# A change to a kernel

A Trainium2 kernel in Tile for eight cores. Each change is traced through the code before it is run; then its result is given, and at the end why.

## The inputs

From the reference program:

~~~python
kernel_name = 'mk_cond_resid_d2_seqx_r4_3406df'
~~~

The reference program's inputs, by name, type and shape, before any split over the cores:

~~~text
x: bfloat16 [8, 256, 512]
cond_2048: bfloat16 [8, 512]
L0_cond_W_emb: bfloat16 [512, 1024]
L0_cond_b_emb: bfloat16 [1024]
L0_cond_g_norm: bfloat16 [512]
L0_cond_W_qkv: bfloat16 [512, 1536]
L0_cond_g_q: bfloat16 [32]
L0_cond_g_k: bfloat16 [32]
L0_cond_W_out: bfloat16 [512, 512]
L1_cond_Wq: bfloat16 [16, 256, 16]
L1_cond_Wk: bfloat16 [16, 256, 16]
L1_cond_Wv: bfloat16 [16, 256, 16]
L1_cond_Wo: bfloat16 [256, 256]
~~~

## The kernel

This version passes the check below.

~~~python
from contextlib import ExitStack
from concourse import bass, mybir
from concourse.libnrt import (
    PhysicalAddress,
    get_dma_mask_from_physical,
    logical_to_physical_core_id,
)
BF = mybir.dt.bfloat16
F32 = mybir.dt.float32
ACT = mybir.ActivationFunctionType
OP = mybir.AluOpType
AX = mybir.AxisListType
ET = mybir.EngineType
CORES = 8
def input_shard_spec():
    b8 = ("core_a", "core_b", "hbm")
    return {"x": (b8, None, None), "L0_cond_W_emb": (None, b8), "L0_cond_b_emb": (b8,)}
def kernel(tc, ins, outs):
    nc = tc.nc
    out = outs[0]
    x, cond = ins["x"], ins["cond_2048"]
    with ExitStack() as st:
        P = st.enter_context(tc.sbuf_pool(name="sb", bufs=1))
        W = st.enter_context(tc.sbuf_pool(name="work", bufs=3))
        PS = st.enter_context(tc.psum_pool(name="ps", bufs=1))
        PQ = [tc.psum_pool(name=f"pq{i}", bufs=1, side=("left", "right")[i]) for i in range(2)]
        pqs = [p.__enter__() for p in PQ]
        PB = []
        def proj(c):
            return pqs[c // 2].tile([128, 512], F32, name=f"proj{c}", tag=f"proj{c}", bufs=1)
        def pair(dtype=F32):
            n = 512 if dtype == F32 else 1024
            return PS.tile([128, n], dtype, name="pair", tag="pair", bufs=2)
        def av(dtype=F32):
            return PS.tile([128, 512 if dtype == F32 else 1024], dtype, name="av", tag="av", bufs=1)
        def mix(dtype=F32):
            n = 512 if dtype == F32 else 1024
            return PS.tile([128, n], dtype, name="mix", tag="mix", bufs=1)
        every = P.tile([128, CORES, 1024], BF, name="every")
        osb = P.tile([128, 2, 2, 256], BF, name="osb")
        nc.scalar.preload_act_table_set("natural_log_exp_and_others")
        xs = P.tile([128, 2, 512], BF, name="xs")
        gn = P.tile([6, 128], BF, name="gn")
        cond8 = P.tile([8, 512], BF, name="cond8")
        brow = P.tile([1, 128], BF, name="brow")
        hrow = P.tile([1, 512], BF, name="hrow")
        wemb = P.tile([128, 4, 128], BF, name="wemb")
        wqkv = P.tile([128, 4, 1536], BF, name="wqkv")
        wout = P.tile([128, 4, 512], BF, name="wout")
        w1 = P.tile([128, 2, 64], BF, name="w1")
        wo = P.tile([16, 16, 256], BF, name="wo")
        hbc = P.tile([128, 512], BF, name="hbc")
        ident = P.tile([128, 128], BF, name="ident")
        warm = P.tile([128, 512], BF, name="warm")
        eps = P.tile([128, 1], F32, name="eps")
        hsel = P.tile([128, 4], BF, name="hsel")
        ident32 = P.tile([8, 8], F32, name="ident32")
        ones = P.tile([1, 128], BF, name="ones")
        fine1 = P.tile([128, 1], BF, name="fine1")
        ggfine = P.tile([128, 1], BF, name="ggfine")
        ggsq = P.tile([128, 1], F32, name="ggsq")
        hfine = P.tile([128, 1], F32, name="hfine")
        norm16 = P.tile([16, 512], BF, name="norm16")
        norms = P.tile([16, 2], F32, name="norms")
        small = P.tile([16, 1], BF, name="small")
        verdict = P.tile([1, 1], mybir.dt.int32, name="verdict")
        v = P.tile([128, 2, 16, 33], BF, name="v")
        v1 = P.tile([128, 4, 17], BF, name="v1")
        qa = P.tile([128, 512], BF, name="qa")
        ka = P.tile([128, 512], BF, name="ka")
        ssq = P.tile([128, 2], F32, name="ssq")
        rstd = P.tile([128, 2], F32, name="rstd")
        lns = P.tile([128, 2], F32, name="lns")
        xn = P.tile([128, 2, 512], BF, name="xn")
        xT = P.tile([128, 4, 256], BF, name="xT")
        xm = P.tile([128, 4, 256], BF, name="xm")
        cc = P.tile([128, 6], F32, name="cc")
        embT = P.tile([128, 4, 8], BF, name="embT")
        mine = P.tile([8, 128], F32, name="mine")
        modr = P.tile([8, 128], F32, name="modr")
        gg = P.tile([128, 1], F32, name="gg")
        mod = P.tile([128, 8], F32, name="mod")
        amul = P.tile([128, 4], F32, name="amul")
        nbm = P.tile([128, 1], F32, name="nbm")
        b = P.tile([128, 512], F32, name="b")
        hmax = P.tile([128, 1], F32, name="hmax")
        b1 = P.tile([128, 512], BF, name="b1")
        b2 = P.tile([128, 512], BF, name="b2")
        r1 = P.tile([128, 512], F32, name="r1")
        woe = P.tile([16, 256], BF, name="woe")
        acc = P.tile([16, 8, 256], F32, name="acc")
        wq = ins["L0_cond_W_qkv"][:, :].rearrange("(c p) n -> p c n", p=128)
        def load_qk(i, hf):
            s = slice(i * 512 + hf * 256, i * 512 + hf * 256 + 256)
            return nc.sync.dma_start(out=wqkv[:, :, s], in_=wq[:, :, s])
        qk = P.tile([128, 4, 512], BF, name="qk")
        o = P.tile([128, 4, 2, 128], BF, name="o")
        live = {}
        def project(c, halves=(0, 1), ks=(0, 1, 2, 3)):
            if ("pq", c) not in live:
                live["pq", c] = av() if c == 3 else proj(c)
            pq = live["pq", c]
            for i in halves:
                for k in ks:
                    nc.tensor.matmul(pq[:, i * 256:(i + 1) * 256],
                                     wqkv[:, k, i * 512 + c * 128:i * 512 + (c + 1) * 128], xm[:, k, :],
                                     start=(k == 0), stop=(k == 3))
        def evacuate(c):
            raw = live["raw", c] = W.tile([128, 512], F32, name="raw", bufs=4)
            nc.vector.tensor_copy(raw[:], live["pq", c][:])
        def square(c):
            sq = live["sq", c] = W.tile([128, 512], BF, name="sq")
            if c >= 2:
                nc.gpsimd.tensor_tensor(sq[:], live["raw", c][:], live["raw", c][:], OP.mult)
            else:
                nc.scalar.activation(sq[:], live["raw" if c else "pq", c][:], ACT.Square)
        def stats(*cs):
            n = len(cs)
            pss = proj(3) if cs[0] < 2 else av()
            for i, c in enumerate(cs):
                for t in range(4):
                    d = i * 16 + t * 4
                    nc.tensor.matmul(pss[:, d:d + 4], live["sq", c][:, t * 128:(t + 1) * 128], hsel[:], start=True, stop=True)
            rs = W.tile([128, 16 * n], F32, name=f"rs{n}")
            nc.scalar.activation(rs[:], pss[:, 0:16 * n], ACT.Ln, bias=eps[:])
            live["rs", cs[0]] = cs, rs
        def rsqrt(c0):
            cs, rs = live["rs", c0]
            n = len(cs)
            rb = W.tile([128, n, 4, 4, 1], BF, name=f"rb{n}")
            nc.scalar.activation(rb[:].rearrange("p c t h o -> p (c t h o)"), rs[:], ACT.Exp, scale=-0.5)
            for i, c in enumerate(cs):
                live["hl", c] = (rb[:, i],)
        def spread(c):
            pr = live["pr", c] = pair()
            for t in range(4):
                for n, part in enumerate(live["hl", c]):
                    for h in range(4):
                        nc.tensor.matmul(pr[32 * h:32 * h + 32, t * 128:(t + 1) * 128],
                                         part[:, t, h, :].broadcast_to([128, 32]), ident[:],
                                         start=True, stop=True)
        def normalize(c):
            raw, pr = live["raw", c], live["pr", c]
            nc.vector.scalar_tensor_tensor(qk[:, c, 0:256], raw[:, 0:256], gg[:], pr[:, 0:256], OP.mult, OP.mult)
            nc.vector.tensor_tensor(qk[:, c, 256:512], raw[:, 256:512], pr[:, 256:512], OP.mult)
        def values(t, ks):
            if ks[0] == 0:
                live["pv", t] = pair() if t else mix()
            pv = live["pv", t]
            for k in ks:
                nc.tensor.matmul(pv[:], xm[:, k, t * 128:(t + 1) * 128], wqkv[:, k, 1024:1536],
                                 start=(k == 0), stop=(k == 3))
        def keep_values(t):
            nc.vector.tensor_copy(v[:, t, :, 0:32], live["pv", t][:].rearrange("p (h d) -> p h d", d=32))
        def scores(c, p, at, pre=()):
            S = big(at)
            Sv = S[:].rearrange("p (i j q) -> p i j q", i=2, j=2)
            for j in range(2):
                for i in range(2):
                    r = 2 * p + i
                    rr = slice(32 * r, 32 * r + 32)
                    nc.tensor.matmul(Sv[:, i, j, :], qk[rr, c, 256 + j * 128:256 + (j + 1) * 128], qk[rr, c, 0:256],
                                     start=True, stop=True)
            for c0 in pre:
                stats(c0)
            E = W.tile([128, 2, 2, 256], BF, name="E", bufs=7)
            nc.scalar.activation(E[:].rearrange("p i j q -> p (i j q)"), S[:], ACT.Exp, scale=32.0 ** -0.5)
            live["E", c, p] = E
        def weigh(c, p):
            E = live["E", c, p]
            if c == 3:
                live["o", c, p] = av() if p else pair()
            elif p == 0:
                live["o", c, 0] = live["o", c, 1] = pair() if c == 1 else av()
            pov = live["o", c, p][:, 0:264].rearrange("p (t h d) -> p t h d", t=2, h=4)
            for i in range(2):
                r = 2 * p + i
                for t in range(2):
                    for j in range(2):
                        nc.tensor.matmul(pov[:, t, r, :], E[:, i, j, t * 128:(t + 1) * 128], v[:, j, 4 * c + r, :],
                                         start=(j == 0), stop=(j == 1))
        def mean(c, lo, hi):
            n = hi - lo
            pov = live["o", c, lo // 2][:, 0:264].rearrange("p (t h d) -> p t h d", t=2, h=4)
            rz = W.tile([128, 2, n, 1], F32, name=f"rz{n}")
            nc.vector.reciprocal(rz[:], pov[:, :, lo:hi, 32:33])
            nc.vector.tensor_tensor(o[:, c, :, 32 * lo:32 * hi].rearrange("p t (h d) -> p t h d", h=n), pov[:, :, lo:hi, 0:32],
                                    rz[:].broadcast_to([128, 2, n, 32]), OP.mult)
        OG = P.tile([128, 4, 320], BF, name="OG")
        def turn_mm(c):
            pt = live["pt", c] = mix()
            for t in range(2):
                nc.tensor.matmul(pt[:, t * 128:(t + 1) * 128], o[:, c, t, :], ident[:], start=True, stop=True)
            if c < 3:
                for t in range(2):
                    nc.tensor.matmul(pt[:, 256:320], o[:, c, t, :], w1[:, t, :], start=(t == 0), stop=(t == 1))
        def turn_out(c):
            n = 320 if c < 3 else 256
            (nc.scalar.copy if c else nc.vector.tensor_copy)(OG[:, c, 0:n], live["pt", c][:, 0:n])
        def turn(c):
            turn_mm(c)
            turn_out(c)
        def compress(c):
            pg = pair()
            for t in range(2):
                nc.tensor.matmul(pg[:, 0:64], o[:, c, t, :], w1[:, t, :], start=(t == 0), stop=(t == 1))
            nc.vector.tensor_copy(OG[:, c, 256:320], pg[:, 0:64])
        def out_start(*halves):
            if 0 in halves:
                live["y"] = [pair(), pair()]
            for h in halves:
                nc.tensor.matmul(live["y"][h][:], ident[:], xs[:, :, h * 256:h * 256 + 256], start=True, stop=False)
        def out_project(c, halves=(0, 1)):
            for h in halves:
                for t in range(2):
                    nc.tensor.matmul(live["y"][h][:, t * 256:(t + 1) * 256], OG[:, c, t * 128:(t + 1) * 128],
                                     wout[:, c, h * 256:h * 256 + 256], start=False, stop=False)
        with tc.manual_schedule(engines={ET.PE, ET.Activation, ET.DVE, ET.Pool, ET.SP}):
            nc.sync.dma_start(out=xs[:, 0, :], in_=x[0, 0:128, :])
            nc.scalar.dma_start(out=xs[:, 1, :], in_=x[0, 128:256, :])
            nc.sync.dma_start(out=cond8[:], in_=cond[:, :])
            nc.scalar.dma_start(out=brow[:], in_=ins["L0_cond_b_emb"][:].rearrange("(o n) -> o n", o=1))
            nc.sync.dma_start(out=wemb[:], in_=ins["L0_cond_W_emb"][:, :].rearrange("(p k) n -> p k n", k=4))
            nc.scalar.dma_start(out=gn[0:4, :], in_=ins["L0_cond_g_norm"][:].rearrange("(c p) -> c p", p=128))
            for i in range(2):
                load_qk(i, 0)
            for i, n in enumerate(("L0_cond_g_q", "L0_cond_g_k")):
                nc.gpsimd.dma_start(out=gn[4 + i:5 + i, :].rearrange("o (r d) -> o r d", d=32),
                                    in_=ins[n][:].rearrange("(o r d) -> o r d", o=1, r=1).broadcast_to([1, 4, 32]))
            nc.gpsimd.memset(ident[:], 0.0)
            nc.gpsimd.affine_select(out=ident[:], in_=ident[:], compare_op=OP.not_equal, fill=1.0,
                                    base=0, pattern=[[-1, 128]], channel_multiplier=1)
            nc.gpsimd.memset(w1[:], 0.0)
            me = nc.gpsimd.partition_id()
            nc.gpsimd.dma_start(out=hrow[:], in_=cond[bass.ds(me, 1), :])
            nc.vector.memset(warm[:], 0.0)
            nc.vector.memset(ones[:], 1.0)
            nc.vector.memset(fine1[:], 1.0)
            nc.vector.memset(eps[:], 1e-6)
            nc.vector.memset(hsel[:], 0.0)
            for r in range(4):
                nc.vector.memset(hsel[32 * r:32 * r + 32, r:r + 1], 1.0 / 32)
            nc.vector.memset(v[:, :, :, 32:33], 1.0)
            nc.vector.memset(v1[:, :, 16:17], 1.0)
            nc.vector.memset(qa[:], 1.0)
            nc.vector.memset(ka[:], 0.0)
            nc.vector.tensor_copy(ident32[:], ident[0:8, 0:8])
            pw = proj(0)
            def keep(n, cols=512):
                for _ in range(n):
                    nc.tensor.matmul(pw[:, 0:cols], warm[:, 0:128], warm[:, 0:cols], start=True, stop=True)
            keep(5)
            keep(1, 256)
            junk = [W.tile([128, 512], BF, name=f"junk{t}") for t in range(2)]
            nc.scalar.activation(junk[0][:], xs[:, 0, :], ACT.Square, accum_out=ssq[:, 0:1])
            nc.scalar.activation(junk[1][:], xs[:, 1, :], ACT.Square, accum_out=ssq[:, 1:2])
            pc = mix(BF)
            for k in range(4):
                nc.tensor.transpose(pc[:, k * 8:(k + 1) * 8], cond8[:, k::4], ident[0:8, 0:8])
            nc.vector.tensor_copy(embT[:].rearrange("p k b -> p (k b)"), pc[:, 0:32])
            keep(1, 256)
            nc.scalar.activation(lns[:], ssq[:], ACT.Ln, scale=1.0 / 512, bias=eps[:])
            nc.scalar.activation(rstd[:], lns[:], ACT.Exp, scale=-0.5)
            for t in range(2):
                nc.vector.tensor_scalar(xn[:, t, :], xs[:, t, :], rstd[:, t:t + 1], None, OP.mult)
            pm = av()
            nc.tensor.matmul(pm[0:8, 0:128], ones[:, 0:8], brow[:], start=True, stop=False)
            for k in range(4):
                nc.tensor.matmul(pm[0:8, 0:128], embT[:, k, :], wemb[:, k, :], start=False, stop=(k == 3))
            nc.scalar.copy(mine[:], pm[0:8, 0:128])
            with tc.collective(replica_groups=[list(range(CORES))], shared_outs=[modr[:]], sems=1) as ca:
                inc = ca.remote_dma_broadcast_einops(modr[:], mine[:], remote_sem=ca.sems[0], rearrange="R S n -> S R n")
                sent = ca.last_trigger
                ca.wait_inc(ca.sems[0], inc, acquire=[modr[:]])
            lv = load_qk(0, 1)
            tc.add_manual_dep(lv.ins, sent.ins.name,
                              mybir.DependencyInfo(mybir.DependencyClass.Sync, mybir.DependencyReason.DATA),
                              reason="the exchange goes first")
            load_qk(1, 1)
            nc.sync.dma_start(out=wqkv[:, :, 1024:1536], in_=wq[:, :, 1024:1536])
            for i, n in enumerate("qkv"):
                at = (0, 32, 48)[i]
                nc.sync.dma_start(out=w1[:, :, at:at + 16], in_=ins["L1_cond_W" + n][1, :, :].rearrange("(c p) n -> p c n", p=128))
            nc.sync.dma_start(out=wout[:], in_=ins["L0_cond_W_out"][:, :].rearrange("(c p) n -> p c n", p=128))
            nc.sync.dma_start(out=wo[:], in_=ins["L1_cond_Wo"][:, :].rearrange("(g d) n -> d g n", d=16))
            keep(1)
            pn = mix(BF)
            nc.tensor.transpose(pn[:, 0:6], gn[:], ident[0:6, 0:6])
            keep(1, 256)
            pts = []
            for h in range(2):
                pt = pair(BF)
                pts.append(pt)
                for i in range(2):
                    c = 2 * h + i
                    for t in range(2):
                        nc.tensor.transpose(pt[:, i * 256 + t * 128:i * 256 + (t + 1) * 128], xn[:, t, c * 128:(c + 1) * 128], ident[:])
            nc.vector.tensor_copy(cc[:], pn[:, 0:6])
            nc.vector.tensor_tensor(gg[:], cc[:, 4:5], cc[:, 5:6], OP.mult)
            nc.vector.tensor_copy(xT[:, 0:2, :].rearrange("p c q -> p (c q)"), pts[0][:, 0:512])
            nc.scalar.copy(xT[:, 2:4, :].rearrange("p c q -> p (c q)"), pts[1][:, 0:512])
            pm = av()
            nc.tensor.matmul(pm[:, 0:8], modr[:], ident32[:], start=True, stop=True)
            nc.vector.tensor_copy(mod[:], pm[:, 0:8])
            nc.vector.scalar_tensor_tensor(amul[:], pm[:, 0:4], 1.0, cc[:, 0:4], OP.add, OP.mult)
            ph = pair()
            nc.tensor.matmul(ph[:], ones[:], hrow[:], start=True, stop=True)
            for c in range(4):
                if c == 2:
                    nc.scalar.activation(xm[:, c, :], xT[:, c, :], ACT.Identity, scale=amul[:, c:c + 1], bias=mod[:, 4 + c:5 + c])
                else:
                    nc.vector.tensor_scalar(xm[:, c, :], xT[:, c, :], amul[:, c:c + 1], mod[:, 4 + c:5 + c], OP.mult, OP.add)
            nc.scalar.copy(hbc[:], ph[:])
            def open_big():
                i = len(PB)
                PQ[i].__exit__(None, None, None)
                ctx = tc.psum_pool(name=f"pb{i}", bufs=1, side=("left", "right")[i], reuse_waits="tile")
                PB.append(st.enter_context(ctx) if i else (ctx, ctx.__enter__()))
            def big(i):
                return (PB[1] if i else PB[0][1]).tile([128, 1024], F32, name=f"big{i}", tag=f"big{i}", bufs=1)
            project(0)
            square(0)
            evacuate(0)
            project(1)
            evacuate(1)
            stats(0)
            rsqrt(0)
            square(1)
            nc.gpsimd.tensor_scalar(b[:], hbc[:], 1.0, 1e30, OP.subtract, OP.mult)
            nc.gpsimd.tensor_copy(ka[32:33, :], b[32:33, :])
            nc.gpsimd.tensor_copy(b1[64:128, :], b[64:128, :])
            nc.gpsimd.tensor_tensor(ka[64:65, :], b[64:65, :], b1[64:65, :], OP.subtract)
            project(2, (0,))
            project(2, (1,), (0, 1))
            spread(0)
            normalize(0)
            project(2, (1,), (2, 3))
            evacuate(2)
            square(2)
            project(3, (0,))
            stats(1)
            rsqrt(1)
            project(3, (1,), (0, 1))
            open_big()
            scores(0, 0, 0)
            project(3, (1,), (2, 3))
            evacuate(3)
            square(3)
            nc.gpsimd.tensor_tensor(r1[96:97, :], b[96:97, :], b1[96:97, :], OP.subtract)
            for c in range(4):
                at = slice(c * 128, (c + 1) * 128)
                nc.gpsimd.tensor_tensor(wout[:, c, at], wout[:, c, at], ident[:], OP.add)
            nc.gpsimd.tensor_copy(b2[96:97, :], r1[96:97, :])
            nc.gpsimd.tensor_tensor(ka[96:97, :], r1[96:97, :], b2[96:97, :], OP.subtract)
            nc.gpsimd.tensor_tensor(acc[:], wo[:, 0:8, :], wo[:, 8:16, :], OP.add)
            nc.gpsimd.tensor_tensor(acc[:, 0:4], acc[:, 0:4], acc[:, 4:8], OP.add)
            nc.gpsimd.tensor_tensor(acc[:, 0:2], acc[:, 0:2], acc[:, 2:4], OP.add)
            nc.gpsimd.tensor_tensor(woe[:], acc[:, 0], acc[:, 1], OP.add)
            spread(1)
            normalize(1)
            nc.vector.tensor_reduce(hmax[:], hbc[:], AX.X, OP.max)
            open_big()
            scores(0, 1, 1)
            values(0, (0, 1))
            stats(2)
            rsqrt(2)
            values(0, (2,))
            scores(1, 0, 0)
            values(0, (3,))
            keep_values(0)
            scores(1, 1, 1, pre=(3,))
            rsqrt(3)
            spread(2)
            normalize(2)
            values(1, (0, 1, 2, 3))
            keep_values(1)
            scores(2, 0, 0)
            spread(3)
            normalize(3)
            scores(2, 1, 1)
            weigh(0, 0)
            weigh(0, 1)
            mean(0, 0, 4)
            nc.vector.tensor_scalar(nbm[:], hmax[:], 1.0, -1e30, OP.subtract, OP.mult)
            nc.vector.tensor_tensor(ggsq[:], gg[:], gg[:], OP.mult)
            nc.vector.tensor_scalar(hfine[:], nbm[:], 0.0, None, OP.not_equal)
            nc.vector.scalar_tensor_tensor(ggfine[:], ggsq[:], 144.0, hfine[:], OP.is_lt, OP.mult)
            weigh(1, 0)
            weigh(1, 1)
            scores(3, 0, 0)
            mean(1, 0, 4)
            turn(0)
            weigh(2, 0)
            scores(3, 1, 1)
            weigh(2, 1)
            mean(2, 0, 4)
            PB[0][0].__exit__(None, None, None)
            PC = st.enter_context(tc.psum_pool(name="pc", bufs=1, reuse_waits="tile"))
            SA, SB = (PC.tile([128, 512], F32, name=n, tag=n, bufs=1) for n in ("sa", "sb"))
            S1 = big(1)
            banks = [(SA[:, 0:256], SB[:, 0:256]), (S1[:, 0:256], S1[:, 512:768])]
            def p1_add(halves, lhs, rhs, start, stop):
                for h in halves:
                    for i in range(2):
                        at = 64 * h + 32 * i
                        m = 32 if i else 16
                        nc.tensor.matmul(banks[h][i][at:at + m, :], lhs[:, 32 * i:32 * i + m], rhs[:, h * 256:h * 256 + 256],
                                         start=start, stop=stop)
            for t in range(2):
                p1_add((0,), w1[:, t, :], xs[:, t, :], t == 0, False)
            turn(1)
            weigh(3, 0)
            mean(3, 0, 2)
            p1_add((0,), OG[:, 0, 256:320], wout[:, 0, :], False, False)
            weigh(3, 1)
            mean(3, 2, 4)
            turn(2)
            for t in range(2):
                p1_add((1,), w1[:, t, :], xs[:, t, :], t == 0, False)
            p1_add((1,), OG[:, 0, 256:320], wout[:, 0, :], False, False)
            p1_add((0, 1), OG[:, 1, 256:320], wout[:, 1, :], False, False)
            compress(3)
            for c in (2, 3):
                p1_add((0, 1), OG[:, c, 256:320], wout[:, c, :], False, c == 3)
            def put_q(h):
                nc.scalar.activation(qa[0:16, h * 256:h * 256 + 256], banks[h][0][64 * h:64 * h + 16, :], ACT.Copy, scale=0.25)
            def put_k(h):
                nc.vector.tensor_tensor(ka[0:16, h * 256:h * 256 + 256], banks[h][1][64 * h + 32:64 * h + 48, :],
                                        hbc[0:16, h * 256:h * 256 + 256], OP.mult)
            E1 = [P.tile([128, 4, 256], BF, name=f"E1_{h}") for h in range(2)]
            hn = [P.tile([128, 2, 16], BF, name=f"hn{h}") for h in range(2)]
            hT = [P.tile([16, 256], BF, name=f"hT{h}") for h in range(2)]
            rz1 = [P.tile([128, 2, 1], F32, name=f"rz1_{h}") for h in range(2)]
            def scores1(h, S, ks):
                n = len(ks)
                for i, k in enumerate(ks):
                    nc.tensor.matmul(S[:, i * 256:(i + 1) * 256], ka[0:97, k * 128:(k + 1) * 128],
                                     qa[0:97, h * 256:h * 256 + 256], start=True, stop=True)
                nc.scalar.activation(E1[h][:, ks[0]:ks[0] + n, :].rearrange("p k q -> p (k q)"), S[:, 0:n * 256], ACT.Exp, bias=nbm[:])
            def norm(i, t):
                nc.vector.scalar_tensor_tensor(norm16[:], t[0:16, :], 1.0, t[0:16, :], OP.mult, OP.mult,
                                               accum_out=norms[:, i:i + 1])
            def weigh_norms():
                nc.vector.tensor_scalar(small[:], norms[:, 0:1], 1e18, None, OP.is_lt)
                nc.vector.scalar_tensor_tensor(small[:], norms[:, 1:2], 1e18, small[:], OP.is_lt, OP.mult)
            def judge():
                pf = SA
                nc.tensor.matmul(pf[0:1, 0:1], small[:], fine1[0:16, :], start=True, stop=False)
                nc.tensor.matmul(pf[0:1, 0:1], ggfine[:], fine1[:], start=False, stop=True)
                nc.vector.tensor_copy(verdict[:], pf[0:1, 0:1])
            def weigh1(h):
                po1 = av()
                po1v = po1[:, 0:34].rearrange("p (a d) -> p a d", d=17)
                for a in range(2):
                    for k in range(4):
                        nc.tensor.matmul(po1v[:, a, :], E1[h][:, k, a * 128:(a + 1) * 128], v1[:, k, :],
                                         start=(k == 0), stop=(k == 3))
                nc.vector.reciprocal(rz1[h][:], po1v[:, :, 16:17])
                nc.vector.tensor_tensor(hn[h][:], po1v[:, :, 0:16], rz1[h][:].broadcast_to([128, 2, 16]), OP.mult)
            def turn1(h, then=None):
                pht = mix(BF)
                for a in range(2):
                    nc.tensor.transpose(pht[0:16, a * 128:(a + 1) * 128], hn[h][:, a, :], ident[:])
                if then:
                    then()
                nc.vector.tensor_tensor(hT[h][:], pht[0:16, 0:256], hbc[0:16, h * 256:h * 256 + 256], OP.mult)
            def finish1(h):
                for e in range(2):
                    nc.tensor.matmul(live["y"][h][:, e * 256:(e + 1) * 256], woe[:, e * 128:(e + 1) * 128], hT[h][:],
                                     start=False, stop=(e == 1))
                (nc.vector.tensor_copy if h else nc.scalar.copy)(osb[:, h].rearrange("p c s -> p (c s)"), live["y"][h][:])
            vT = P.tile([64, 512], BF, name="vT")
            def put_v(h):
                (nc.vector.tensor_copy if h else nc.scalar.copy)(vT[32:64, h * 256:h * 256 + 256],
                                                                 banks[h][1][64 * h + 32:64 * h + 64, :])
            def turn_v():
                pv = av(BF)
                for a in range(4):
                    nc.tensor.transpose(pv[:, a * 32:(a + 1) * 32], vT[32:64, a * 128:(a + 1) * 128], ident[32:64, 32:64])
                nc.vector.tensor_copy(v1[:, :, 0:16], pv[:, 0:128].rearrange("p (a d) -> p a d", d=32)[:, :, 16:32])
            put_q(0)
            put_k(0)
            put_q(1)
            put_v(0)
            put_k(1)
            put_v(1)
            turn_mm(3)
            scores1(0, SA, (0, 1))
            out_start(0)
            scores1(0, SB, (2, 3))
            turn_out(3)
            norm(0, ka)
            out_project(0, (0,))
            turn_v()
            norm(1, qa)
            weigh_norms()
            out_project(1, (0,))
            out_project(2, (0,))
            weigh1(0)
            scores1(1, S1, (0, 1, 2, 3))
            turn1(0, judge)
            out_project(3, (0,))
            finish1(0)
            weigh1(1)
            out_start(1)
            out_project(0, (1,))
            turn1(1)
            for c in (1, 2, 3):
                out_project(c, (1,))
            finish1(1)
            good = nc.values_load(verdict[:], engines=[ET.PE, ET.Activation, ET.DVE, ET.Pool, ET.SP])
        with tc.If(good != 144, preferred_fallthrough_block=False):
            for c in range(4):
                for r in range(4):
                    rr = slice(32 * r, 32 * r + 32)
                    for t in range(2):
                        sp = mix()
                        nc.tensor.matmul(sp[:, 0:256], qk[rr, c, t * 128:(t + 1) * 128], qk[rr, c, 256:512], start=True, stop=True)
                        nm = W.tile([128, 1], F32, name="nm")
                        nc.vector.tensor_reduce(nm[:], sp[:, 0:256], AX.X, OP.max)
                        nc.vector.tensor_scalar(nm[:], nm[:], -(32.0 ** -0.5), None, OP.mult)
                        e0 = W.tile([128, 256], BF, name="e0")
                        nc.scalar.activation(e0[:], sp[:, 0:256], ACT.Exp, scale=32.0 ** -0.5, bias=nm[:])
                        pe = av()
                        for j in range(2):
                            nc.tensor.matmul(pe[:, j * 128:(j + 1) * 128], e0[:, j * 128:(j + 1) * 128], ident[:], start=True, stop=True)
                        eT = W.tile([128, 256], BF, name="eT")
                        nc.vector.tensor_copy(eT[:], pe[:, 0:256])
                        po = mix()
                        for j in range(2):
                            nc.tensor.matmul(po[:, 0:33], eT[:, j * 128:(j + 1) * 128], v[:, j, 4 * c + r, :], start=(j == 0), stop=(j == 1))
                        rz = W.tile([128, 1], F32, name="rzs")
                        nc.vector.reciprocal(rz[:], po[:, 32:33])
                        nc.vector.tensor_scalar(o[:, c, t, rr], po[:, 0:32], rz[:], None, OP.mult)
                pt = mix()
                for t in range(2):
                    nc.tensor.matmul(pt[:, t * 128:(t + 1) * 128], o[:, c, t, :], ident[:], start=True, stop=True)
                nc.vector.tensor_copy(OG[:, c, 0:256], pt[:, 0:256])
            y0f = P.tile([128, 2, 512], F32, name="y0f")
            y0 = P.tile([128, 2, 512], BF, name="y0")
            for t in range(2):
                py = pair()
                nc.tensor.matmul(py[:], ident[:], xs[:, t, :], start=True, stop=False)
                for c in range(4):
                    nc.tensor.matmul(py[:], OG[:, c, t * 128:(t + 1) * 128], wout[:, c, :], start=False, stop=(c == 3))
                nc.vector.tensor_copy(y0f[:, t, :], py[:])
                nc.scalar.copy(y0[:, t, :], py[:])
            pq1 = mix()
            for t in range(2):
                nc.tensor.matmul(pq1[0:48, :], w1[:, t, 0:48], y0[:, t, :], start=(t == 0), stop=(t == 1))
            nc.scalar.activation(qa[0:16, :], pq1[0:16, :], ACT.Copy, scale=0.25)
            nc.vector.tensor_tensor(ka[0:16, :], pq1[32:48, :], hbc[0:16, :], OP.mult)
            pv1 = av()
            for a in range(4):
                for t in range(2):
                    nc.tensor.matmul(pv1[:, a * 16:(a + 1) * 16], y0[:, t, a * 128:(a + 1) * 128], w1[:, t, 48:64],
                                     start=(t == 0), stop=(t == 1))
            nc.vector.tensor_copy(v1[:, :, 0:16], pv1[:, 0:64].rearrange("p (a d) -> p a d", d=16))
            hT1 = P.tile([16, 512], BF, name="hT1")
            for a in range(4):
                aa = slice(a * 128, (a + 1) * 128)
                sp = mix()
                nc.tensor.matmul(sp[:], qa[0:97, aa], ka[0:97, :], start=True, stop=True)
                nm = W.tile([128, 1], F32, name="nm")
                nc.vector.tensor_reduce(nm[:], sp[:], AX.X, OP.max, negate=True)
                e1 = W.tile([128, 512], BF, name="e1")
                nc.scalar.activation(e1[:], sp[:], ACT.Exp, bias=nm[:])
                pe = av()
                for k in range(4):
                    nc.tensor.matmul(pe[:, k * 128:(k + 1) * 128], e1[:, k * 128:(k + 1) * 128], ident[:], start=True, stop=True)
                eT1 = W.tile([128, 512], BF, name="eT1")
                nc.vector.tensor_copy(eT1[:], pe[:])
                po = mix()
                for k in range(4):
                    nc.tensor.matmul(po[:, 0:17], eT1[:, k * 128:(k + 1) * 128], v1[:, k, :], start=(k == 0), stop=(k == 3))
                rz = W.tile([128, 1], F32, name="rzs")
                nc.vector.reciprocal(rz[:], po[:, 16:17])
                hs = W.tile([128, 16], BF, name="hs")
                nc.vector.tensor_scalar(hs[:], po[:, 0:16], rz[:], None, OP.mult)
                pt = mix(BF)
                nc.tensor.transpose(pt[0:16, 0:128], hs[:], ident[:])
                nc.vector.tensor_tensor(hT1[:, aa], pt[0:16, 0:128], hbc[0:16, aa], OP.mult)
            for e in range(2):
                po = pair()
                nc.tensor.matmul(po[:], woe[:, e * 128:(e + 1) * 128], hT1[:], start=True, stop=True)
                l1 = W.tile([128, 512], F32, name="l1")
                nc.vector.tensor_copy(l1[:], po[:])
                nc.gpsimd.tensor_tensor(osb[:, :, e, :], l1[:].rearrange("p (h s) -> p h s", h=2),
                                        y0f[:, e, :].rearrange("p (h s) -> p h s", h=2), OP.add)
        ov = out[:, :, :].rearrange("r (c p) (h s) -> p h r c s", p=128, h=2)
        ev = every[:].rearrange("p r (h c s) -> p h r c s", h=2, c=2)
        with tc.collective(replica_groups=[list(range(CORES))], shared_outs=[every[:]], sems=14) as cc_:
            for arm in tc.SwitchCoreId([ET.Pool, ET.SP, ET.Activation], n=512):
                rank = arm.logical % CORES
                root = logical_to_physical_core_id(arm.logical - rank, arm.node_id_4, trn_type="TRN2")
                if rank == 0:
                    cc_.wait_entry_barrier(synchronizes=[every[:]])
                    nc.sync.dma_start(out=ov[:, 0, 0], in_=osb[:, 0])
                    for h in range(2):
                        if h == 1:
                            nc.sync.dma_start(out=ov[:, 1, 0], in_=osb[:, 1])
                        for r in range(1, CORES):
                            src = logical_to_physical_core_id(arm.logical + r, arm.node_id_4, trn_type="TRN2")
                            lanes = bin(get_dma_mask_from_physical(src, root)).count("1")
                            cc_.wait_inc(cc_.sems[h * 7 + r - 1], lanes, acquire=[every[:, r, h * 512:(h + 1) * 512]])
                            eng = nc.scalar if r % 2 else nc.sync
                            eng.dma_start(out=ov[:, h, r], in_=ev[:, h, r])
                else:
                    pa = PhysicalAddress.from_phys(root, node_id=arm.node_id_4)
                    m = get_dma_mask_from_physical(arm.pa.phys, root)
                    for h in range(2):
                        cc_.remote_dma(every[:, rank, h * 512:(h + 1) * 512], osb[:, h].rearrange("p c s -> p (c s)"),
                                       remote_sem=cc_.sems[h * 7 + rank - 1],
                                       pid=pa.pnc, routing_id=pa.rid, dma_engine_mask=m)
~~~

## The check

Each version is built for the chip and then run in the instruction-level simulator with its race detector on. The run must end, and the outputs must be finite and agree with the reference within bounds. A version can fail by a data race, a semaphore race, a deadlock, NaN or inf, wrong values, a read of memory that it has not written, or a refusal by the build. The simulator fills memory that was never written with NaN and refuses most reads of bytes that still belong to an earlier tile. Tile gives a tile its slot at its first write; tiles of one tag take their slots in the order in which the code first writes them, while other ready work may be reordered; a deadlock over slots is found when the kernel is built. The race detector takes semaphore waits and drains, with what follows from them, as order. Queue order serves between TensorE's matmuls and transposes, except in the row-tile case below; on another engine it does not order a compute instruction's write after an earlier compute instruction's read, whatever the distance. It also counts as data races, when nothing orders them, two engines on one PSUM bank and 32-partition quadrant, reads included; two matmuls from different row tiles of one tiling mode into one bank and quadrant; and two Pool instructions in which different Q7 cores both read or both write the same 16 partitions, the cores being counted from each operand's start partition. A wait on an engine's compute instruction covers its earlier compute instructions. Most reads of SBUF or PSUM bytes last written under another tensor's name are refused, padding included.

## Change 1, to the kernel above

~~~diff
--- before.py
+++ after.py
@@ -48,7 +48,8 @@
         wqkv = P.tile([128, 4, 1536], BF, name="wqkv")
         wout = P.tile([128, 4, 512], BF, name="wout")
         w1 = P.tile([128, 2, 64], BF, name="w1")
-        wo = P.tile([16, 16, 256], BF, name="wo")
+        wo = P.tile([128, 2, 256], BF, name="wo")
+        sel = P.tile([128, 16], BF, name="sel")
         hbc = P.tile([128, 512], BF, name="hbc")
         ident = P.tile([128, 128], BF, name="ident")
         warm = P.tile([128, 512], BF, name="warm")
@@ -60,9 +61,9 @@
         ggfine = P.tile([128, 1], BF, name="ggfine")
         ggsq = P.tile([128, 1], F32, name="ggsq")
         hfine = P.tile([128, 1], F32, name="hfine")
-        norm16 = P.tile([16, 512], BF, name="norm16")
-        norms = P.tile([16, 2], F32, name="norms")
-        small = P.tile([16, 1], BF, name="small")
+        squares = P.tile([128, 128], F32, name="squares")
+        norms = P.tile([128, 1], F32, name="norms")
+        small = P.tile([128, 1], BF, name="small")
         verdict = P.tile([1, 1], mybir.dt.int32, name="verdict")
         v = P.tile([128, 2, 16, 33], BF, name="v")
         v1 = P.tile([128, 4, 17], BF, name="v1")
@@ -88,7 +89,6 @@
         b2 = P.tile([128, 512], BF, name="b2")
         r1 = P.tile([128, 512], F32, name="r1")
         woe = P.tile([16, 256], BF, name="woe")
-        acc = P.tile([16, 8, 256], F32, name="acc")
         wq = ins["L0_cond_W_qkv"][:, :].rearrange("(c p) n -> p c n", p=128)
         def load_qk(i, hf):
             s = slice(i * 512 + hf * 256, i * 512 + hf * 256 + 256)
@@ -196,7 +196,7 @@
                     nc.tensor.matmul(pt[:, 256:320], o[:, c, t, :], w1[:, t, :], start=(t == 0), stop=(t == 1))
         def turn_out(c):
             n = 320 if c < 3 else 256
-            (nc.scalar.copy if c else nc.vector.tensor_copy)(OG[:, c, 0:n], live["pt", c][:, 0:n])
+            (nc.scalar.copy if c in (1, 2) else nc.vector.tensor_copy)(OG[:, c, 0:n], live["pt", c][:, 0:n])
         def turn(c):
             turn_mm(c)
             turn_out(c)
@@ -245,6 +245,7 @@
             nc.vector.memset(qa[:], 1.0)
             nc.vector.memset(ka[:], 0.0)
             nc.vector.tensor_copy(ident32[:], ident[0:8, 0:8])
+            nc.vector.tensor_reduce(sel[:], ident[:].rearrange("p (g d) -> p d g", d=16), AX.X, OP.max)
             pw = proj(0)
             def keep(n, cols=512):
                 for _ in range(n):
@@ -282,7 +283,7 @@
                 at = (0, 32, 48)[i]
                 nc.sync.dma_start(out=w1[:, :, at:at + 16], in_=ins["L1_cond_W" + n][1, :, :].rearrange("(c p) n -> p c n", p=128))
             nc.sync.dma_start(out=wout[:], in_=ins["L0_cond_W_out"][:, :].rearrange("(c p) n -> p c n", p=128))
-            nc.sync.dma_start(out=wo[:], in_=ins["L1_cond_Wo"][:, :].rearrange("(g d) n -> d g n", d=16))
+            nc.sync.dma_start(out=wo[:], in_=ins["L1_cond_Wo"][:, :].rearrange("(t p) n -> p t n", p=128))
             keep(1)
             pn = mix(BF)
             nc.tensor.transpose(pn[:, 0:6], gn[:], ident[0:6, 0:6])
@@ -352,10 +353,6 @@
                 nc.gpsimd.tensor_tensor(wout[:, c, at], wout[:, c, at], ident[:], OP.add)
             nc.gpsimd.tensor_copy(b2[96:97, :], r1[96:97, :])
             nc.gpsimd.tensor_tensor(ka[96:97, :], r1[96:97, :], b2[96:97, :], OP.subtract)
-            nc.gpsimd.tensor_tensor(acc[:], wo[:, 0:8, :], wo[:, 8:16, :], OP.add)
-            nc.gpsimd.tensor_tensor(acc[:, 0:4], acc[:, 0:4], acc[:, 4:8], OP.add)
-            nc.gpsimd.tensor_tensor(acc[:, 0:2], acc[:, 0:2], acc[:, 2:4], OP.add)
-            nc.gpsimd.tensor_tensor(woe[:], acc[:, 0], acc[:, 1], OP.add)
             spread(1)
             normalize(1)
             nc.vector.tensor_reduce(hmax[:], hbc[:], AX.X, OP.max)
@@ -411,16 +408,15 @@
             turn(1)
             weigh(3, 0)
             mean(3, 0, 2)
-            p1_add((0,), OG[:, 0, 256:320], wout[:, 0, :], False, False)
             weigh(3, 1)
             mean(3, 2, 4)
             turn(2)
+            p1_add((0,), OG[:, 0, 256:320], wout[:, 0, :], False, False)
             for t in range(2):
                 p1_add((1,), w1[:, t, :], xs[:, t, :], t == 0, False)
+            compress(3)
             p1_add((1,), OG[:, 0, 256:320], wout[:, 0, :], False, False)
-            p1_add((0, 1), OG[:, 1, 256:320], wout[:, 1, :], False, False)
-            compress(3)
-            for c in (2, 3):
+            for c in (1, 2, 3):
                 p1_add((0, 1), OG[:, c, 256:320], wout[:, c, :], False, c == 3)
             def put_q(h):
                 nc.scalar.activation(qa[0:16, h * 256:h * 256 + 256], banks[h][0][64 * h:64 * h + 16, :], ACT.Copy, scale=0.25)
@@ -437,17 +433,8 @@
                     nc.tensor.matmul(S[:, i * 256:(i + 1) * 256], ka[0:97, k * 128:(k + 1) * 128],
                                      qa[0:97, h * 256:h * 256 + 256], start=True, stop=True)
                 nc.scalar.activation(E1[h][:, ks[0]:ks[0] + n, :].rearrange("p k q -> p (k q)"), S[:, 0:n * 256], ACT.Exp, bias=nbm[:])
-            def norm(i, t):
-                nc.vector.scalar_tensor_tensor(norm16[:], t[0:16, :], 1.0, t[0:16, :], OP.mult, OP.mult,
-                                               accum_out=norms[:, i:i + 1])
-            def weigh_norms():
-                nc.vector.tensor_scalar(small[:], norms[:, 0:1], 1e18, None, OP.is_lt)
-                nc.vector.scalar_tensor_tensor(small[:], norms[:, 1:2], 1e18, small[:], OP.is_lt, OP.mult)
             def judge():
-                pf = SA
-                nc.tensor.matmul(pf[0:1, 0:1], small[:], fine1[0:16, :], start=True, stop=False)
-                nc.tensor.matmul(pf[0:1, 0:1], ggfine[:], fine1[:], start=False, stop=True)
-                nc.vector.tensor_copy(verdict[:], pf[0:1, 0:1])
+                nc.tensor.matmul(SA[0:1, 0:1], small[:], fine1[:], start=True, stop=True)
             def weigh1(h):
                 po1 = av()
                 po1v = po1[:, 0:34].rearrange("p (a d) -> p a d", d=17)
@@ -457,12 +444,10 @@
                                          start=(k == 0), stop=(k == 3))
                 nc.vector.reciprocal(rz1[h][:], po1v[:, :, 16:17])
                 nc.vector.tensor_tensor(hn[h][:], po1v[:, :, 0:16], rz1[h][:].broadcast_to([128, 2, 16]), OP.mult)
-            def turn1(h, then=None):
+            def turn1(h):
                 pht = mix(BF)
                 for a in range(2):
                     nc.tensor.transpose(pht[0:16, a * 128:(a + 1) * 128], hn[h][:, a, :], ident[:])
-                if then:
-                    then()
                 nc.vector.tensor_tensor(hT[h][:], pht[0:16, 0:256], hbc[0:16, h * 256:h * 256 + 256], OP.mult)
             def finish1(h):
                 for e in range(2):
@@ -474,10 +459,19 @@
                 (nc.vector.tensor_copy if h else nc.scalar.copy)(vT[32:64, h * 256:h * 256 + 256],
                                                                  banks[h][1][64 * h + 32:64 * h + 64, :])
             def turn_v():
-                pv = av(BF)
+                pv = live["tv"] = av(BF)
                 for a in range(4):
-                    nc.tensor.transpose(pv[:, a * 32:(a + 1) * 32], vT[32:64, a * 128:(a + 1) * 128], ident[32:64, 32:64])
+                    aa = slice(a * 128, (a + 1) * 128)
+                    nc.tensor.transpose(pv[:, a * 32:(a + 1) * 32], vT[32:64, aa], ident[32:64, 32:64])
+                    for i, t in enumerate((qa, ka)):
+                        nc.tensor.transpose(pv[:, 128 + a * 32 + i * 16:144 + a * 32 + i * 16], t[0:16, aa], ident[0:16, 0:16])
                 nc.vector.tensor_copy(v1[:, :, 0:16], pv[:, 0:128].rearrange("p (a d) -> p a d", d=32)[:, :, 16:32])
+                nc.vector.scalar_tensor_tensor(squares[:], pv[:, 128:256], 1.0, pv[:, 128:256], OP.mult, OP.mult, accum_out=norms[:])
+                nc.vector.scalar_tensor_tensor(small[:], norms[:], 1e18, ggfine[:], OP.is_lt, OP.mult)
+            def fold_heads():
+                for t in range(2):
+                    nc.tensor.matmul(live["y"][1][0:16, 0:256], sel[:], wo[:, t, :], start=(t == 0), stop=(t == 1))
+                nc.vector.tensor_copy(woe[:], live["y"][1][0:16, 0:256])
             put_q(0)
             put_k(0)
             put_q(1)
@@ -489,16 +483,16 @@
             out_start(0)
             scores1(0, SB, (2, 3))
             turn_out(3)
-            norm(0, ka)
+            turn_v()
+            scores1(1, S1, (0, 1, 2, 3))
+            fold_heads()
             out_project(0, (0,))
-            turn_v()
-            norm(1, qa)
-            weigh_norms()
-            out_project(1, (0,))
-            out_project(2, (0,))
             weigh1(0)
-            scores1(1, S1, (0, 1, 2, 3))
-            turn1(0, judge)
+            for c in (1, 2):
+                out_project(c, (0,))
+            judge()
+            nc.vector.tensor_copy(verdict[:], SA[0:1, 0:1])
+            turn1(0)
             out_project(3, (0,))
             finish1(0)
             weigh1(1)
@@ -509,7 +503,7 @@
                 out_project(c, (1,))
             finish1(1)
             good = nc.values_load(verdict[:], engines=[ET.PE, ET.Activation, ET.DVE, ET.Pool, ET.SP])
-        with tc.If(good != 144, preferred_fallthrough_block=False):
+        with tc.If(good != 128, preferred_fallthrough_block=False):
             for c in range(4):
                 for r in range(4):
                     rr = slice(32 * r, 32 * r + 32)
~~~

### Trace

1. The diff, hunk by hunk.
 - `wo` becomes [128, 2, 256]; `sel` [128, 16] BF is new.
 - `norm16` and the old `norms`/`small` become `squares` [128, 128] F32, `norms` [128, 1], `small` [128, 1] BF.
 - `acc` goes.
 - `turn_out(3)` moves from ScalarE to VectorE.
 - A `tensor_reduce` fills `sel` from `ident`.
 - The `wo` load uses "(t p) n -> p t n".
 - Four Pool adds that made `woe` go.
 - The `p1_add` calls and `compress(3)` are reordered.
 - `norm` and `weigh_norms` go; `judge` becomes one matmul into `SA`.
 - `turn1` loses `then`.
 - `turn_v` gains eight transposes of `qa`/`ka` into the `av` tile, plus `squares` and `small`.
 - `fold_heads` writes `live["y"][1]` and then `woe`.
 - The tail is reordered, and `good != 144` becomes `good != 128`.

2. Space. `acc` frees 8192 bytes per partition and `wo` shrinks from 8192 to 1024. `sel` and `squares` add 32 and 512. Growth is negative.

3. Does `sel` with the new `wo` give the old head sum? `sel[p, d]` = max over g of `ident[p, 16g+d]`, which is 1 exactly when p mod 16 = d. Row 128t+p of `Wo` has d = p mod 16. `sel.T @ wo[:, t, :]` for t = 0, 1 therefore sums all 16 groups: 8 per t. K=128, M=16, N=256 is one bank region. `ident` is written by Pool before the reduce. The reduce is a max, so the BF output accumulates nothing. The values are right.

4. Who owns `live["y"][1]` when `fold_heads` writes it? `out_start(0)` makes both `pair` tiles, and y[0] is first written there. y[1] is first written by `fold_heads`, where formerly `out_start(1)` did it. The earlier `pair` users, `weigh(3, 0)` and `compress(3)`, are read by `mean` and `tensor_copy` before that in the code. `out_start(1)` later writes y[1] with start=True, after the VectorE copy to `woe`; Tile tracks this as write after read. `woe` is written before `finish1(0)` reads it. No gap is left there.

5. The `p1_add` reorder. For h=0, `w1·xs` opens at t=0 with start. Then c=0 comes after `turn(2)`, and c=1, 2, 3 follow, ending at c=3. For h=1 `w1·xs` opens, then c=0, then 1, 2, 3. Each OG column block 256:320 is written by `turn_out` or by `compress(3)` ahead of its reader. Outputs at 64h and 64h+32 use K=128 with different column tiles, so no row tiles differ. `turn_out(3)` on VectorE copies columns 0:256, which `turn_mm(3)` wrote. This closes.

6. `scores1(1, S1, ...)` moved earlier. It rewrites S1, which `put_q(1)`, `put_k(1)` and `put_v(1)` read; all three come before it. `judge` writes `SA[0:1, 0:1]` after the Exp of `scores1(0, SA, ...)` has read SA; this is a tracked dependency across engines. The copy to `verdict` reads what `judge` wrote.

7. The constant 128. `small[p]` = (norms[p] < 1e18) × `ggfine[p]`, with `ggfine` 0 or 1. The sum over 128 partitions is 128 when all are good. The old value was 16 + 128 = 144. It matches.

8. `turn_v`: are all columns read by `squares` written? Columns are 128 + 32a + 16i, width 16. a=0: 128 and 144. a=2: 192 and 208. a=3: 224 and 240, ending at 256. All of 128:256 is written. Each run is 16 two-byte elements starting on a 4-byte boundary, so the paired PE writes land where named. The tile is 2 KiB, one bank.

9. Which parts of the array do these transposes use? The first is `vT[32:64, aa]` with `ident[32:64, 32:64]`: K=32 from start partition 32, M=128, hence row tile 32. The added ones are `t[0:16, aa]` with `ident[0:16, 0:16]`: K=16 from start partition 0, M=128, hence row tile 0 of the same 32-row mode. All write partitions 0:128 of `pv`, so every quadrant of one bank. For a=0 the order is vT (row 32), qa (row 0), ka (row 0); for a=1 it is vT (row 32) again; for a=3 the same.
 Does their disjoint column range help? No: the Trainium skill's page on PSUM states that TensorE writes from different row tiles of one tiling mode into one bank and quadrant collide, even though MATMULs otherwise complete in order.

10. Does a wait separate them? Tile gives two TensorE instructions queue order only. The inputs `vT`, `qa` and `ka` come from `put_v`, `put_q` and `put_k`, and none of those reads a transpose result of `turn_v`. A wait on them therefore says nothing of the previous transpose's completion. The VectorE readers come only after all twelve. Nothing orders vT's transpose a=0 with qa's, or ka's a=0 with vT's a=1. The surrounding code keeps row tiles apart: `scores` puts i=0 and i=1 in different banks through `Sv[:, i, j, :]`, where i steps 512 fp32 columns, and its two j writes share one row tile. The old `turn_v` had only row tile 32. The new one lacks such separation on every schedule, since the engines are under `manual_schedule` in code order.

11. The operands of `squares`: `pv[:, 128:256]` is both in0 and in1, both in PSUM. The Trainium skill's page on PSUM says a VectorE instruction may take at most one tensor input from PSUM and that the second is read as zeros without an error. With zeros, `norms` is 0, `small` equals `ggfine`, and the guard on q and k norms is dead; with drawn inputs the verdict stays 128 and the output does not change. Whether the build refuses such an instruction is not settled by the printed lines; a refusal would come before any run.

12. Weighing. Values, slots and the verdict constant hold. The row-tile collision in `turn_v` is certain and matches what the race detector counts. The two PSUM inputs are a second fault, visible first only if the build tests for it. The forecast is a data race in the `av` bank between the `vT` transposes and those of `qa` and `ka`, with a build refusal as the alternative.

Verdict before the run: it fails with a data race (chance of passing: 6 in 100).

### Result

The version was refused by the build.

~~~text
AssertionError: scalar_tensor_tensor: in0 and in1 cannot both be in PSUM; an instruction reads at most one non-scalar input from PSUM (copy one to SBUF first)
~~~

## Trying a fix

Step 11 found it: the message's in0 and in1 are both `pv[:, 128:256]` in the `scalar_tensor_tensor` that fills `squares`. A repair supplies an SBUF copy. The collision of steps 9 and 10 remains behind it, so the `qa`/`ka` transposes need another bank than `vT`'s.

~~~diff
--- before.py
+++ after.py
@@ -63,4 +63,5 @@
         hfine = P.tile([128, 1], F32, name="hfine")
         squares = P.tile([128, 128], F32, name="squares")
+        turned = P.tile([128, 128], BF, name="turned")
         norms = P.tile([128, 1], F32, name="norms")
         small = P.tile([128, 1], BF, name="small")
@@ -460,12 +461,13 @@
                                                                  banks[h][1][64 * h + 32:64 * h + 64, :])
             def turn_v():
-                pv = live["tv"] = av(BF)
+                pv, pqk = av(BF), mix(BF)
                 for a in range(4):
                     aa = slice(a * 128, (a + 1) * 128)
                     nc.tensor.transpose(pv[:, a * 32:(a + 1) * 32], vT[32:64, aa], ident[32:64, 32:64])
                     for i, t in enumerate((qa, ka)):
-                        nc.tensor.transpose(pv[:, 128 + a * 32 + i * 16:144 + a * 32 + i * 16], t[0:16, aa], ident[0:16, 0:16])
+                        nc.tensor.transpose(pqk[:, a * 32 + i * 16:16 + a * 32 + i * 16], t[0:16, aa], ident[0:16, 0:16])
                 nc.vector.tensor_copy(v1[:, :, 0:16], pv[:, 0:128].rearrange("p (a d) -> p a d", d=32)[:, :, 16:32])
-                nc.vector.scalar_tensor_tensor(squares[:], pv[:, 128:256], 1.0, pv[:, 128:256], OP.mult, OP.mult, accum_out=norms[:])
+                nc.vector.tensor_copy(turned[:], pqk[:, 0:128])
+                nc.vector.scalar_tensor_tensor(squares[:], turned[:], 1.0, turned[:], OP.mult, OP.mult, accum_out=norms[:])
                 nc.vector.scalar_tensor_tensor(small[:], norms[:], 1e18, ggfine[:], OP.is_lt, OP.mult)
             def fold_heads():
~~~

Both tensor inputs now lie in SBUF. Row tile 0 writes only the `mix` bank and row tile 32 only the `av` bank. `turn_out(3)` reads the previous `mix` tile before `turn_v`, and `turn1(0)` takes the next one after the copy, so the single slot does not deadlock. `turned` adds 256 bytes per partition, well below what `acc` frees. The remaining risk is a refusal in `fold_heads` or `judge`, which the build had not reached. Chance of passing: 88 in 100.

The patched version passed the check.

The run confirms that the refusal is gone, with every `qa`/`ka` transpose in the `mix` bank; the patched version was not run on a chip. The patch cures the fault and keeps the change's aim, at the price of one more VectorE copy and of the `mix` slot's waits on `turn_out(3)` and by `turn1(0)`. The SBUF copy was not tested alone, so the collision is not proven by a run.

## Why change 1 failed

The message itself states the rule: one instruction reads at most one non-scalar input from PSUM. It counts operands, so naming one slice twice does not help. Before the change, `norm` also named one tensor twice, but that was `qa` or `ka`, both in SBUF. The refusal did not ask for the transposes to move to another bank.

On a chip. The build refuses this version, so no program exists and nothing reaches a chip.

The trace in hindsight. Step 11 found the cause but left the refusal as "not settled by the printed lines", and step 12 ranked it below the row-tile collision. The check's text lists a refusal by the build among the ways to fail, without naming this operand rule, and the PSUM page describes what the chip does, a silent read of zeros. The printed lines thus left open whether the build tests for it. Since a version is built before it is run, such a test speaks before any race report.

Steps 9 and 10 name a second fault: `vT[32:64, aa]` (row tile 32) and `t[0:16, aa]` (row tile 0) write one bank and the same quadrants with no wait between them. That reading fits the stated rule, but no run shows it: the failing version never ran, and the patched version no longer mixes the two row tiles in one bank. Step 12's "certain" therefore rests on the rule alone.

The counts in steps 2, 7 and 8 hold. Step 8's columns are all written, but that does not make them a legal pair of operands.

To carry over. When a change makes a two-tensor VectorE instruction read a PSUM tile directly, whatever wrote that tile, check the pool of in0 and of in1, even if they are the same slice. This build refuses the form with both in PSUM; a scalar operand does not count towards the limit.
